# A change to a kernel

A Trainium2 kernel in Tile. Each change is traced through the code before it is run; then its result is given, and at the end why.

## The inputs

From the reference program:

~~~python
kernel_name = 'mk_decoder_postln_d1_seqx_r8_9e42a9'
~~~

The reference program's inputs, by name, type and shape:

~~~text
x: float32 [8, 128, 512]
ctx_4096: float32 [8, 128, 512]
L0_attn_scales_q: float32 [4, 4096]
L0_attn_scales_k: float32 [4, 1024]
L0_attn_scales_v: float32 [4, 1024]
L0_attn_scales_o: float32 [32, 512]
L0_attn_qw_q: int32 [512, 4096]
L0_attn_qw_k: int32 [512, 1024]
L0_attn_qw_v: int32 [512, 1024]
L0_attn_qw_o: int32 [4096, 512]
L0_xattn_Wq: float32 [512, 512]
L0_xattn_bq: float32 [512]
L0_xattn_Wk: float32 [512, 512]
L0_xattn_bk: float32 [512]
L0_xattn_Wv: float32 [512, 512]
L0_xattn_bv: float32 [512]
L0_ffn_weight: float32 [512, 512]
L0_ffn_lora_A: float32 [8, 512, 16]
L0_ffn_lora_B: float32 [8, 16, 512]
L0_ffn_gw1: float32 [32, 512]
L0_ffn_gb1: float32 [32]
L0_ffn_ln_gamma: float32 [32]
L0_ffn_ln_beta: float32 [32]
L0_ffn_gw2: float32 [8, 32]
L0_ffn_gb2: float32 [8]
~~~

## The kernel

This version passes the check below. Parts that the changes do not touch are left out, as marked.

~~~python
import math
from contextlib import ExitStack
import concourse.bass as bass
import concourse.tile as tile
from concourse import mybir
from concourse.bass import ts
from concourse.masks import make_causal_mask, make_identity
from concourse._compat import with_exitstack
F32 = mybir.dt.float32
F32R = mybir.dt.float32r
BF16 = mybir.dt.bfloat16
I32 = mybir.dt.int32
# ... lines 13 to 16 left out
P = 128
B, S, D = 8, 128, 512
N = B * S
KT = D // P
NH, NKV, HD = 32, 8, 128
REP = NH // NKV
COLS = (REP + 2) * HD
ZERO = 8.0
XH, XD = 16, 32
NE, R, TOPK = 8, 16, 2
GH = 4 * NE
FW = D + NE * R + GH
CAPACITY = int(3.0 * N / NE)
ALPHA = 1.0 / R
EPS = 1e-5
NEG = -1e30
HALF = 4
HN = HALF * S
LOAD = 10
# ... lines 36 to 41 stand in the diff
W_AT = (16, 17, 18, 23)
X_AT = (14, 15, 16, 17)
RAMP = 11
# ... lines 45 to 51 stand in the diff
SUM_ORDER = (0, 1, 2)
DIRECT = (6,)
FACTORS_AT = (1, 2)
WEIGH0_ON = 'vvgg'
WEIGH1_ON = 'vvgg'
LADD_AT = 4
GSUM_ON = 'g'
AV_SEQ = 'LAHXfNEJBWWhhGffKkfkMPWW'
GATES = ((0, 4, 'av'), (4, 2, 'sc'), (6, 1, 'po'), (7, 1, 'tr'))
# ... lines 61 to 63 left out
EVACUATE_ON = 'a'
LAST = (4, 5, 3, 0, 1, 2, 6, 7)
AGAIN = ((0, 'po'), (1, 'av'), (2, 'tr'))
END_SEQ = 'XefNPgfoTEfhGfOTfchusCfwppUUsFFfwpFDrFDfUrFDrFDFDFDDD'
SOFT_ON = 'v'
LOW_TURNS = ((0, 4, 'tr'), (4, 4, 'av'))
SPREADS = ((4, 2, 'v'), (0, 4, 'v'), (6, 2, 'g'))
WEIGHT_TURNS = ((0, 2, 'po'), (2, 4, 'av'), (6, 2, 'tr'))
# ... lines 72 to 78 stand in the diff
D_EXP = 3
D_NORM = 6
# ... lines 81 to 93 stand in the diff
S_EXP = 3
S_NORM = 7
# ... lines 96 to 105 stand in the diff
DELAYS = {
    "pl": (S_PL, D_PL),
    "cl": (S_CL, D_CL),
    "exp": (S_EXP, D_EXP),
    "norm": (S_NORM, D_NORM),
# ... lines 111 to 133 stand in the diff
def decoder_kernel(ctx: ExitStack, tc: tile.TileContext, a: dict, out: bass.AP):
    nc = tc.nc
    const = ctx.enter_context(tc.tile_pool(name="const", bufs=1))
    stat = ctx.enter_context(tc.tile_pool(name="stat", bufs=4))
    banks = ctx.enter_context(tc.tile_pool(name="banks", bufs=1, space=PSUM))
    def bank(tag, name, shape=(P, 512)):
        return banks.tile(
            list(shape), F32, tag=tag, name=name, bufs=BANKS[tag]
        )
    def pool(name, side="left", bufs=1):
        cm = tc.tile_pool(name=name, bufs=bufs, side=side)
        return cm, cm.__enter__()
    def close(cm):
# ... lines 147 to 162 stand in the diff
    def split(hi, lo, src, lo_engine=None):
        nc.scalar.copy(hi, src)
        (lo_engine or nc.vector).tensor_tensor(lo, src, f32(hi), ALU.subtract)
    def split2(hi, lo, src, n=1):
        nc.scalar.copy(hi, src)
        later(n, lambda: nc.vector.tensor_tensor(lo, src, f32(hi), ALU.subtract))
    def statistics(x, name, wait=0, aggregations=None, eps=None):
        st = stat.tile([P, 6], F32, tag="bn", name=f"bn_{name}")
# ... lines 171 to 173 left out
        def epsilon(engine):
            engine.tensor_scalar(rstd[:], mv[:, 1:2], EPS, None, ALU.add)
# ... lines 176 to 185 left out
        else:
            aggregations.append(aggregate)
        if aggregations is None:
            later(wait, power)
        else:
            aggregations.append(power)
        return mv, rstd
    def normalised(x, name):
# ... lines 194 to 198 left out
        nc.vector.tensor_scalar(rstd[:], mv[:, 1:2], EPS, None, ALU.add)
        nc.gpsimd.tensor_tensor(rstd[:], rstd[:], minus_half[:], ALU.pow)
        nmr = stat.tile([P, 1], F32, tag="nmr", name=f"nmr_{name}")
        nc.gpsimd.tensor_scalar(nmr[:], mv[:, 0:1], rstd[:], -1.0, ALU.mult, ALU.mult)
        return lambda: nc.scalar.activation(x, x, AF.Identity, scale=rstd[:], bias=nmr[:])
    def layernorm(dst, t, tag, wait=0):
        mv, rstd = statistics(acc[:, t, :], f"{tag}{t}", wait)
        return lambda: nc.vector.tensor_scalar(dst, acc[:, t, :], mv[:, 0:1], rstd[:], ALU.subtract, ALU.mult)
    delayed, slot, starting, instance = [], [0], [True], {}
    def later(n, f, projects=False):
        if slot[0] == 0 or n == 0:
            return f()
        delayed.append((slot[0] + n, f, projects))
    def delay(name):
        return DELAYS[name][0 if starting[0] else 1]
    def engine(name):
        n = instance[name] = instance.get(name, -1) + 1
        first = FIRST_ON[name]
        return nc.vector if (first[n] if n < len(first) else THEN_ON[name]) == "v" else nc.gpsimd
    def tick():
        slot[0] += 1
        due = sorted((d for d in delayed if d[0] <= slot[0]), key=lambda d: d[0])
        delayed[:] = [d for d in delayed if d[0] > slot[0]]
        for d in due:
            d[1]()
    def flush(of=(False, True)):
# ... lines 225 to 228 left out
    att_cm, att = pool("att")
    proj_cm, proj = pool("proj", "right")
    xp_cm, xp = pool("xp", "right")
    xh = xp.tile([P, KT, N], F32R, name="xh")
    xl = xp.tile([P, KT, N], F32R, name="xl")
    def load_qkv(g, w, kt):
        raw = proj.tile([P, COLS], I32, tag="raw", name=f"raw{g}_{kt}", bufs=3)
        nc.sync.dma_start(raw[:], a["qkv"][g, kt])
# ... lines 237 to 252 stand in the diff
        def whole(kt):
            if kt == 0:
                parts.append(bank("proj", f"ps{n}"))
            for i, (y, x) in enumerate(((w[:, kt, ts(j, HD)], xh), (w0_low(j)[:, kt, :], xh), (w[:, kt, ts(j, HD)], xl))):
                nc.tensor.matmul(
                    parts[0][:], y, x[:, kt, ts(hf, HN)], start=(kt == 0 and i == 0), stop=(kt == KT - 1 and i == 2)
                )
            if kt == KT - 1:
                nc.scalar.copy(dst, parts[0][:])
# ... lines 262 to 265 left out
        def group(kt):
            ps = bank("proj", f"ps{n}_{kt}")
            for i, x in enumerate((xh, xl)):
                nc.tensor.matmul(
                    ps[:], w[:, kt, ts(j, HD)], x[:, kt, ts(hf, HN)], start=(i == 0), stop=(i == 1)
                )
            sc = scales[:, g, j, kt : kt + 1]
            if kt == 0:
                p = proj.tile([P, HN], F32, tag="part", name=f"part{n}", bufs=4)
                nc.scalar.activation(p[:], ps[:], AF.Copy, scale=sc)
                parts.append(p)
            else:
                to = dst if kt == KT - 1 else parts[0][:]
                nc.vector.scalar_tensor_tensor(to, ps[:], sc, parts[0][:], ALU.mult, ALU.add)
# ... lines 280 to 282 left out
    def table(x):
        return x.unsqueeze(1).to_broadcast([P, HALF, S])
    def seqs(x):
        return x.rearrange("p (b s) -> p b s", b=HALF)
    def roped(g, hf, w, j, dst, m):
        n = f"{g}_{hf}_{j}"
        h = HD // 2
        x = proj.tile([P, HN], F32, tag="x", name=f"x{n}", bufs=3)
        def rope():
            sw = proj.tile([P, HN], F32, tag="sw", name=f"sw{n}", bufs=3)
            nc.sync.dma_start(sw[0:h], x[h:P])
            nc.sync.dma_start(sw[h:P], x[0:h])
            t = proj.tile([P, HN], F32, tag="t", name=f"t{n}", bufs=2)
            later(delay("cos"), lambda: engine("cos").tensor_tensor(seqs(t[:]), seqs(x[:]), table(cos_t[m]), ALU.mult), True)
# ... lines 297 to 322 stand in the diff
        for r in range(REP):
            nc.tensor.matmul(sc[:, r, :], t["q"][:, r, ts(j, S)], t["k"][:, ts(j, S)], start=True, stop=True)
        nmx = stat.tile([P, REP], F32, tag="nmx", name=f"nmx{n}")
        p = att.tile([P, REP, S], F32, tag="p", name=f"p{n}", bufs=LEAD + 1)
        for r in range(REP):
            nc.vector.tensor_tensor_reduce(
                out=p[:, r, :], in0=sc[:, r, :], in1=causal[:], scale=-1.0, scalar=3e38,
                op0=ALU.add, op1=ALU.min, accum_out=nmx[:, r : r + 1],
            )
        den = stat.tile([P, REP], F32, tag="den", name=f"den{n}")
        rden = stat.tile([P, REP], F32, tag="rden", name=f"rden{n}")
        def exponentials():
            for r in range(REP):
                nc.scalar.activation(
                    p[:, r, :], p[:, r, :], AF.Exp, scale=-1.0, bias=nmx[:, r : r + 1],
                    accum_out=den[:, r : r + 1],
                )
        def normalise():
            nc.vector.reciprocal(rden[:], den[:])
            nc.gpsimd.tensor_tensor(p[:], p[:], rden[:].unsqueeze(2).to_broadcast([P, REP, S]), ALU.mult)
        later(delay("exp"), exponentials)
        later(delay("norm"), normalise)
        return p
    def attention_turn(g, b, p):
        n = f"{g}_{b}"
# ... lines 348 to 393 stand in the diff
    def load_x(hf, k):
# ... lines 395 to 401 stand in the diff
    PIECES = [(slice(2 * i, 2 * i + 2), REP - 1, 2) for i in range(2)]
# ... lines 403 to 409 stand in the diff
        c = slice(j * HD, (j + m) * HD)
        nc.sync.dma_start(wraw[:, kts, c], wview[0][:, kts, c])
    def piece(x, n):
        return x.rearrange("p (k c) -> p k c", c=PIECES[n][2] * HD)
    def spread(n, tag):
        ps = bank(tag, f"spread{n}")[:, : sizes[n]]
        nc.tensor.matmul(ps, one_row, spread_w0[:1, starts[n] : starts[n + 1]], start=True, stop=True)
        return piece(ps, n)
    def load_spread(n0, n1):
        c = slice(starts[n0], starts[n1])
        nc.sync.dma_start(spread_w0[:, c], a["scales_first"][0, c].partition_broadcast(P))
    def scale_w0(n, scs):
        kts, j, m = PIECES[n]
        c = slice(j * HD, (j + m) * HD)
        x = piece(proj.tile([P, HN], F32, tag="part", name=f"scaled{n}", bufs=4)[:, : sizes[n]], n)
        nc.vector.scalar_tensor_tensor(x, wraw[:, kts, c], ZERO, scs, ALU.subtract, ALU.mult)
        nc.scalar.copy(w[:, kts, c], x)
        e = nc.vector if W0_ON[n] == "v" else nc.gpsimd
        if j + m <= REP:
            e.tensor_tensor(w0_q[:, kts, c], x, f32(w[:, kts, c]), ALU.subtract)
        else:
            for i in range(m):
                ci = slice(i * HD, (i + 1) * HD)
                e.tensor_tensor(w0_low(j + i)[:, kts, :], x[:, :, ci], f32(w[:, kts, ts(j + i, HD)]), ALU.subtract)
# ... lines 434 to 441 left out
    causal32 = proj.tile([P, P], F32, tag="x", name="causal32", bufs=3)
    make_causal_mask(nc, causal32, NEG)
    nc.vector.tensor_copy(causal[:], causal32[:])
    gw2 = const.tile([GH + 1, NE], F32, name="gw2")
    xb = {m: const.tile([P, KT], F32, name=f"xb{m}") for m in "kq"}
    rows = {"gb1": const.tile([P, GH], F32, name="row_gb1")}
    columns = {m: const.tile([GH, 1], F32, name=f"column_{m}") for m in ("gamma", "beta")}
    def load_small():
        nc.sync.dma_start(gw2[:], a["gw2T"])
        for m in "kq":
            nc.sync.dma_start(xb[m][:], a[f"b{m}T"])
        for m in columns:
            nc.sync.dma_start(columns[m][:], a[m])
# ... lines 455 to 477 stand in the diff
        bv_raw = att.tile([P, HN], F32, tag="k", name="bv_raw", bufs=2)[:2, :]
        nc.sync.dma_start(bv_raw, a["bv"].partition_broadcast(2))
        bias = kv.tile([2, D], F32R, name="bv_rows")
        both = kv.tile([2, P], F32R, name="both_rows")
        xk["cm"], work = pool("xwork", "right")
        c = xk["c"] = {
            m: [work.tile([P, HALF, KT, S], F32R, tag=f"c{m}{hf}", name=f"ctx{m}{hf}") for hf in range(2)] for m in "hl"
        }
        w = xk["w"]
        def bias_rows():
            nc.scalar.activation(both[:], ident[:2, :], AF.Copy, bias=1.0, scale=0.0)
            nc.scalar.copy(bias[:], bv_raw)
            nc.vector.tensor_tensor(bv_raw, bv_raw, f32(bias[:]), ALU.subtract)
            nc.vector.tensor_scalar(bias[:], f32(bias[:]), ident[:2, 0:1], None, ALU.mult)
            nc.vector.scalar_tensor_tensor(bias[:], bv_raw, ident[:2, 1:2], f32(bias[:]), ALU.mult, ALU.add)
        def context(hf, n):
            for kt in range(KT):
                x = (
                    c["h"][hf][:, :, kt, :],
                    c["l"][hf][:, :, kt, :],
                    seqs(xk[f"ctx{hf}"][:, kt, :]),
                    nc.gpsimd if kt % 2 else nc.vector,
                )
                later(n + 3 * kt, lambda x=x: split(*x))
        def keys(hf, o):
            half_c = {m: x[hf].rearrange("p b k s -> p k b s") for m, x in c.items()}
            def dst():
                if len(xk["kT"]) == hf:
                    xk["kT"].append(kv.tile([P, KT, HN], F32, tag=f"kT{hf}", name=f"xkT{hf}"))
                return xk["kT"][hf][:, o, :]
            return x_projection(dst, "k", w["k"], half_c, hf, o)
        def vals(t):
            bk = []
            hf, j = divmod(t, HALF)
            def part(kt):
                if kt == 0:
                    bk.append(bank("proj", f"pxv{t}"))
                for i, (x, y) in enumerate((("h", "h"), ("h", "l"), ("l", "h"))):
                    nc.tensor.matmul(
                        bk[0][:], c[x][hf][:, j, kt, :], w["v"][y][:, kt, :], start=(kt == 0 and i == 0), stop=False
                    )
                if kt == KT - 1:
                    nc.tensor.matmul(bk[0][:], both[:], bias[:], start=False, stop=True)
                    nc.scalar.copy(values_of(t), bk[0][:])
# ... lines 522 to 528 stand in the diff
                late.extend(keys(hf, o))
        for t in range(B):
            values_late.extend(vals(t))
        xk["work"], xk["kv"], xk["v"] = work, kv, []
# ... lines 533 to 539 stand in the diff
        bk = []
        def part(kt):
            if kt == 0:
                bk.append(bank("proj", f"px{m}{hf}_{o}"))
            ps = seqs(bk[0]) if m == "k" else bk[0]
            for i, (p, y) in enumerate((("h", "h"), ("h", "l"), ("l", "h"))):
                nc.tensor.matmul(
                    ps[:],
                    w[p][:, kt, ts(o, P)],
                    x[y][:, kt],
                    start=(kt == 0 and i == 0),
                    stop=(kt == KT - 1 and i == 2),
                )
            if kt == KT - 1:
                nc.scalar.activation(dst(), bk[0][:], AF.Identity, bias=xb[m][:, o : o + 1])
        return [lambda kt=kt: part(kt) for kt in range(KT)]
    qkv_w, o_w, halves = {0: w}, {0: wo}, {}
    def half(h):
        g, hf = divmod(h, 2)
        if g not in o_w:
            o_w[g] = new_o(g)
        return projections(g, hf, qkv_w[g], o_w[g])
    ctx.enter_context(tc.manual_schedule(engines=ORDERED))
    slot[0] = 1
    halves[0], units = half(0)
    probs = {}
    load_spread(last, last + 1)
    load_w0(last)
    load_x(1, 0)
    load_x(1, 1)
    scs = [spread(n, ("sc", "tr")[n]) for n in range(2)]
    scs += [piece(spread_w0[:, starts[n] : starts[n + 1]], n) for n in range(2, len(PIECES))]
    for n in range(2):
        scale_w0(n, scs[n])
    for kt in range(KT):
        split_x(0, kt)
    for i in range(2 * KT):
        units.pop(0)()
        tick()
        if i in W0_AT:
# ... lines 580 to 585 stand in the diff
    for i, u in enumerate(units, KT):
        tick()
# ... lines 588 to 594 stand in the diff
            b = PROBS_AT.index(i)
            probs[b] = attention_probs(0, b, halves[0])
        u()
        tick()
    units = more
    assert len(units) <= RAMP + WINDOW[3]
    turned, outs = {}, []
    steps = NKV * B
    def at(s):
        g, b = divmod(s, B)
        return g, b, halves[s // HALF]
    for s in range(steps):
        g, b, t = at(s)
        if s == STARTING:
            starting[0] = False
        w = (s + LEAD) % HALF
        if w == 0:
            h = (s + LEAD) // HALF + 1
            if h < 2 * NKV:
# ... lines 614 to 634 stand in the diff
        b0 = HALF - LEAD
        if b0 <= b < b0 + KT and g + 2 < NKV:
            if b == b0:
                qkv_w[g + 2] = new_qkv(g + 2)
            load_qkv(g + 2, qkv_w[g + 2], b - b0)
# ... lines 640 to 646 stand in the diff
            tick()
            if what == "p":
                done += 1
                n = len(now) * done // slots - len(now) * (done - 1) // slots
                start = len(now) * (done - 1) // slots
                for u in now[start : start + n]:
                    u()
            elif what == "T":
                turned[s] = attention_turn(g, b, probs.pop(s))
            elif what == "A":
# ... lines 657 to 668 stand in the diff
    e2_cm, e2 = pool("e2")
    xq_cm, xq = pool("xq")
    xr_cm, xr = pool("xr", "right")
    x1 = [
# ... lines 673 to 679 stand in the diff
        nc.sync.dma_start(raw[:], a["WqT"][ts(kt, P), :])
        return lambda: split(wq["h"][:, kt, :], wq["l"][:, kt, :], raw[:], nc.gpsimd)
    turn_n = [0]
    def other_bank(name, shape=(P, 512)):
        turn_n[0] += 1
        return bank(("sc", "tr", "av", "po")[turn_n[0] % 4], name, shape)
    def transposed(tr, t):
        for kt in range(KT):
            nc.tensor.transpose(tr[:, kt, :], acc[:, t, ts(kt, P)], ident[:])
        return tr
    wq_loads = []
    for t in range(B):
        n = VALUES_FIRST * (t + 1) // B - VALUES_FIRST * t // B
# ... lines 693 to 695 left out
        if wq_loads:
            wq_loads.pop(0)()
        if t < KT:
            wq_loads.append(load_wq(t))
        tr = transposed(other_bank(f"tr_x1{t}", (P, KT, S)), t)
        hf, c = t // HALF, ts(t % HALF, S)
        split(x1[hf]["h"][:, :, c], x1[hf]["l"][:, :, c], tr[:])
# ... lines 703 to 707 left out
    def scores_of(c):
        k = c // 4
        if k not in quads:
            memory = {4: (e2, "x1h"), 5: (e2, "x1l"), 6: (xk["work"], "cl0"), 7: (xk["work"], "cl1")}
            if k in memory:
                pl, tag = memory[k]
                quads[k] = pl.tile([P, 4, HALF, S], F32, tag=tag, name=f"E{k}")
            else:
                quads[k] = ep.tile([P, 4, HALF, S], F32, tag=f"E{k}", name=f"E{k}")
# ... lines 717 to 721 left out
    SIZES = (4,) * EARLY + LATE_GROUPS
    FIRST = [sum(SIZES[:i]) for i in range(GROUPS + 1)]
# ... lines 724 to 727 left out
    tops, lsum, sums, added, order, at_end = {}, [], {}, {}, list(SUM_ORDER), []
# ... lines 729 to 734 left out
    def add_up():
        while order and order[0] in sums:
            k = order[0]
            n, terms = sums[k]
# ... lines 739 to 777 left out
    def close_group(gi):
        c0, n = FIRST[gi], SIZES[gi]
        early, last = gi < EARLY, gi == GROUPS - 1
        direct = gi in DIRECT
        part = None if direct else ep.tile([P, HALF, S], F32, tag="part", name=f"part{gi}", bufs=1)
# ... lines 783 to 787 left out
        def add(i):
# ... lines 789 to 804 left out
        at = max(soft[1], soft[2])
# ... lines 806 to 841 left out
        for _ in range(POPS if chunk(hf, m, rg) >= 2 * XH - 4 else 1):
# ... lines 843 to 860 left out
    for hf in range(2):
# ... lines 862 to 879 left out
    fw = xk["work"].tile([P, KT, D], F32, tag="xwvh", name="fw")
    fg = fwp.tile([P, KT, FW - D], F32, name="fg")
    lb = fwp.tile([P, D], F32, name="lb")
    for kt in range(KT):
# ... lines 884 to 886 left out
    for kt in range(KT):
# ... lines 888 to 890 left out
    def open_ffn():
        nonlocal fp, tmp, h, hT, onehot, chosen, top, pr, rank, ones, orders, weights, earlier, minus_one
        cm, fp = pool("f")
        shared = xk["work"].tile([P, 2, B, S], F32, tag="ch1", name="tmp_hT")
# ... lines 895 to 909 left out
        weights = fp.tile([P, TOPK, B, NE], F32, name="weights")
# ... lines 911 to 918 left out
        of, other = (rank[:].unsqueeze(i).to_broadcast([P, NE, NE]) for i in (2, 1))
# ... lines 920 to 924 left out
    total = ep.tile([P, HALF, S], F32, tag="part", name="total", bufs=1)[:, : 1 + LATE, :]
# ... lines 926 to 931 left out
        hf, j = divmod(b, HALF)
# ... lines 933 to 939 left out
    def turn_x2(t):
        tr = transposed(bank("tr", f"tr_x2{t}", (P, KT, S)), t)
        x2f[t] = fp.tile([P, KT, S], F32, tag="x2f", name=f"x2f{t}", bufs=3)
        nc.scalar.copy(x2f[t][:], tr[:])
    def gate_in(t):
        ps = bank("av", f"pg{t}", (P, FW - D))
        for kt in range(KT):
# ... lines 947 to 952 left out
    def main_product(t, tag):
        def part(kt):
            if t not in outp:
                outp[t] = bank(tag, f"pf{t}")
            nc.tensor.matmul(
                outp[t][:], x2f[t][:, kt, :], fw[:, kt, :], start=(kt == 0), stop=False, skip_group_check=True
            )
        return [lambda kt=kt: part(kt) for kt in range(KT)]
    def gate_turn(t, n, tag):
        tr = bank(tag, f"trh{t}", (P, 4, S))
# ... lines 963 to 972 left out
    def gate_top(t, n, pg):
# ... lines 974 to 977 left out
        def choose(k):
            gates = second[:] if k else pg[:]
            oh, largest = onehot[:, k, t : t + n, :], top[:, k, t : t + n]
# ... lines 981 to 1001 left out
        def values():
            both = second[:]
            (nc.gpsimd if SOFT_ON == "g" else nc.vector).tensor_tensor(
                both, onehot[:, :, t, :], rank_tiles[0][:, 0].unsqueeze(1).to_broadcast([P, TOPK, NE]), ALU.mult
            )
            nc.vector.tensor_reduce(top[:, :, t], both, AX.X, ALU.add)
# ... lines 1008 to 1013 left out
    def gate_softmax(t, n):
        p0, p1 = (pr[:, k, t : t + n] for k in range(TOPK))
        engine = nc.gpsimd if t and SOFT_ON == "g" else nc.vector
# ... lines 1017 to 1038 left out
    def engine_of(m, on=WEIGH_ON):
# ... lines 1040 to 1047 left out
    x2f, apply, norm, fill, avs, pg = {}, {}, {}, [], {}, {}
    def cross_values(i):
        av = bank("sc", f"xav{i}", (P, KT, S))
        hf, j = divmod(i, HALF)
# ... lines 1052 to 1061 left out
        avs[i] = fwp.tile([P, KT, S], F32, tag="raw", name=f"avs{i}", bufs=KT)
        nc.scalar.copy(avs[i][:], av[:])
    def cross_residual(i):
        tr = bank("po", f"tr_av{i}", (P, KT, S))
        for m in range(KT):
            nc.tensor.transpose(tr[:, m, :], avs[i][:, m, :], ident[:])
        res = acc[:, i, :].rearrange("p (d h) -> p d h", h=XH)
        nc.vector.tensor_tensor(
            res, res, tr[:].rearrange("p m (g d) -> p d m g", g=4).rearrange("p d m g -> p d (m g)"), ALU.add
        )
        apply[i] = normalised(acc[:, i, :], f"x{i}")
    def evacuate(t):
        if EVACUATE_ON == "a":
            nc.scalar.copy(acc[:, t, :], outp.pop(t)[:])
        else:
            nc.vector.tensor_copy(acc[:, t, :], outp.pop(t)[:])
    def gate(k, what):
# ... lines 1079 to 1081 left out
        elif what == "H":
            pg[k] = gate_top(t, n, gate_out(t, n, tag))
        else:
            pg[k].pop(0)()
    def step(what, i, state):
        if what == "L" and i - 1 in apply:
            apply.pop(i - 1)()
        elif what == "W" and i + 2 < B:
            m = state["w"] = state.get("w", -1) + 1
            weigh(i + 2, m, engine_of(m))
        elif what == "A" and i < B:
            cross_values(i)
        elif what == "B" and i < B:
            cross_residual(i)
        elif what == "X" and i:
            turn_x2(i - 1)
        elif what == "P" and i:
            norm[i - 1] = gate_in(i - 1)
        elif what == "N" and norm:
            norm.pop(min(norm))()
        elif (what == "G" and i == GATE_IN) or (what in "Hh" and i == GATE_IN + 1):
            gate(0, what)
        elif what == "M" and i == B - 1:
            apply.pop(i)()
        elif what == "k" and i == B - 1:
            gate(1, "h")
        elif what in "JK" and i == B - 1:
            gate(1, "GH"["JK".index(what)])
        elif what == "E" and i in EVACUATE:
            evacuate(EVACUATE.index(i))
        elif what == "f" and fill:
            fill.pop(0)()
    for i in range(B):
        state = {}
        for what in AV_SEQ:
            step(what, i, state)
# ... lines 1118 to 1124 stand in the diff
    allowed = fp.tile([P, TOPK, NE], F32, name="allowed")
    counts = []
    def count():
        if not counts:
            gate(3, "h")
            counts.append(bank("tr", "pcount", (P, TOPK, NE)))
            nc.tensor.matmul(counts[0][:], ones[:], earlier[:], start=True, stop=False)
            for t in range(LATE_SOFT, B - 1):
                nc.tensor.matmul(counts[0][:], ones[:], onehot[:, :, t, :], start=False, stop=False)
            return
        pc, t = counts[0], B - 1
        nc.tensor.matmul(pc[:], ones[:], onehot[:, :, t, :], start=False, stop=True)
        nc.vector.tensor_scalar(allowed[:], pc[:], float(CAPACITY), ALPHA, ALU.is_le, ALU.mult)
    def weight(t, n):
        nc.vector.tensor_tensor(
            weights[:, :, t : t + n, :],
            chosen[:, :, t : t + n, :],
            allowed[:].unsqueeze(2).to_broadcast([P, TOPK, n, NE]),
            ALU.mult,
        )
    def spread_weight(t, n, on):
        x, y = (weights[:, k, t : t + n, :].unsqueeze(3).to_broadcast([P, n, NE, R]) for k in range(TOPK))
        (nc.gpsimd if on == "g" else nc.vector).tensor_tensor(spread_out[:, t : t + n], x, y, ALU.add)
    def turn_low(n, size, tag):
        tr = bank(tag, f"trt{n}", (P, size, S))
        for i in range(size):
            nc.tensor.transpose(tr[:, i, :], tmp[:, LAST[n + i], :], ident[:])
        nc.scalar.copy(lows[:, n : n + size, :], tr[:])
    def turn_weight(n, size, tag):
        tr = bank(tag, f"trw{n}", (P, size, S))
        for i in range(size):
            nc.tensor.transpose(tr[:, i, :], shared_low[:, 1, LAST[n + i], :], ident[:])
        nc.vector.tensor_tensor(allowed_low[:, n : n + size, :], lows[:, n : n + size, :], tr[:], ALU.mult)
    def again(t, tag):
        outp[t] = bank(tag, f"pa{t}")
        nc.tensor.matmul(outp[t][:], ident[:], acc[:, t, :], start=True, stop=False, skip_group_check=True)
    def finish(n):
        t = LAST[n]
        whole = t in outp
        ps = outp[t] if whole else bank("tr", f"pl{t}")
        nc.tensor.matmul(ps[:], allowed_low[:, n, :], lb[:], start=not whole, stop=True, skip_group_check=True)
        y = ps[:]
        if not whole:
            y = acc[:, t, :]
            nc.vector.tensor_tensor(y, y, ps[:], ALU.add)
        mine = []
        mv, rstd = statistics(y, f"f{t}", aggregations=mine, eps=nc.vector if n >= B - 2 else None)
        while aggregations:
            aggregations.pop(0)()
        if n % 3 == 0:
            o = fp.tile([P, D], F32, tag="x2f", name=f"o{t}", bufs=3)
        else:
            o = fwp.tile([P, D], F32, tag="raw", name=f"o{t}", bufs=KT)
# ... lines 1178 to 1196 left out
    ends, before, aggregations = list(range(B)), [], []
    for what in END_SEQ:
# ... lines 1199 to 1214 left out
        elif what in "go":
# ... lines 1216 to 1218 left out
        elif what in "eE":
# ... lines 1220 to 1222 left out
        elif what in "cC":
# ... lines 1224 to 1234 left out
        elif what == "U":
            weight_turns.pop(0)()
        elif what in "FQ":
            while LAST[ends[0]] == 7 and fill:
                fill.pop(0)()
            if more:
                assert LAST[ends[0]] not in [t for t, _ in AGAIN] or LAST[ends[0]] in outp
            before.append(finish(ends.pop(0)))
            while what == "F" and aggregations:
                aggregations.pop(0)()
        elif what == "D":
            while len(before) == 1 and aggregations:
                aggregations.pop(0)()
            before.pop(0)()
# ... lines 1249 to 1251 left out
    close(xk["cm"])
    close(xk["kvcm"])
    close(e2_cm)
def kernel(**inputs):
# ... lines 1256 to 1259 left out
    def flatT(x):
        return x.reshape(-1, x.shape[-1]).T
    inv_freq = (1.0 / np.float32(10000.0) ** (np.arange(0, HD, 2, dtype=np.float32) / np.float32(HD))).astype(
# ... lines 1263 to 1265 left out
    cos, sin = np.cos(freqs), np.sin(freqs)
    cos, sin = np.concatenate([cos, cos]), np.concatenate([-sin, sin])
    scale = np.float32(1.0 / math.sqrt(HD))
    def by_head(x, heads):
        x = x.reshape(-1, P, NKV, heads * HD)
        return x.transpose(2, 0, 1, 3)
    def scales_by_head(x, heads):
        return x.reshape(KT, NKV, heads, HD).transpose(3, 1, 2, 0)
    def first_scales():
        q, k, v = (i[f"L0_attn_scales_{m}"][:, : n * HD] for m, n in (("q", REP), ("k", 1), ("v", 1)))
        early = np.concatenate([q[:, (REP - 1) * HD :], k], axis=1)
        return np.concatenate([x.reshape(-1) for x in (early, q[:, : (REP - 1) * HD], v)])[None]
    laid_out = {
        "x": i["x"],
        "xT": flatT(i["x"]),
        "ctxT": flatT(i["ctx_4096"]),
        "tables": np.stack([cos, cos * scale, sin, sin * scale], axis=1),
        "qkv": np.concatenate(
            [by_head(i[f"L0_attn_qw_{m}"], n) for m, n in (("q", REP), ("k", 1), ("v", 1))], axis=3
        ),
        "scales_first": first_scales(),
        "scales_qkv": np.concatenate(
# ... lines 1288 to 1294 stand in the diff
        "bqT": i["L0_xattn_bq"].reshape(KT, P).T,
        "bkT": i["L0_xattn_bk"].reshape(KT, P).T,
        "bv": i["L0_xattn_bv"],
        "fw": np.concatenate(
            [
                i["L0_ffn_weight"].T,
                i["L0_ffn_lora_A"].transpose(1, 0, 2).reshape(D, NE * R),
                i["L0_ffn_gw1"].T,
# ... lines 1303 to 1305 left out
        "loraB": i["L0_ffn_lora_B"].reshape(NE * R, D),
# ... lines 1307 to 1317 left out
    out = nc.dram_tensor("out", (B, S, D), F32, kind="ExternalOutput").ap()
# ... lines 1319 to 1322 left out
~~~

## The check

Each version is built for the chip and then run in the instruction-level simulator with its race detector on. The run must end, and the outputs must be finite and agree with the reference within bounds. A version can fail by a data race, a semaphore race, a deadlock, NaN or inf, wrong values, a read of memory that it has not written, or a refusal by the build. The simulator fills memory that was never written with NaN and refuses most reads of bytes that still belong to an earlier tile. Tile gives a tile its slot at its first write; tiles of one tag take their slots in the order in which the code first writes them, while other ready work may be reordered; a deadlock over slots is found when the kernel is built. The race detector takes semaphore waits and drains, with what follows from them, as order. Queue order serves between TensorE's matmuls and transposes, except in the row-tile case below; on another engine it does not order a compute instruction's write after an earlier compute instruction's read, whatever the distance. It also counts as data races, when nothing orders them, two engines on one PSUM bank and 32-partition quadrant, reads included; two matmuls from different row tiles of one tiling mode into one bank and quadrant; and two Pool instructions in which different Q7 cores both read or both write the same 16 partitions, the cores being counted from each operand's start partition. A wait on an engine's compute instruction covers its earlier compute instructions. Most reads of SBUF or PSUM bytes last written under another tensor's name are refused, padding included.

## Change 1, to the kernel above

~~~diff
--- before.py
+++ after.py
@@ -36,6 +36,8 @@
 OTHERS = {mybir.EngineType.DVE, mybir.EngineType.Activation, mybir.EngineType.Pool}
 ORDERED = OTHERS | {mybir.EngineType.PE}
 LEAD = 2
+LATE_UNITS = 4
+ATT_END = 'OOKOOXKOOXKOOXKOOXKOOKOOKOOKKKKKXKXKXKXK'
 PROBS_AT = (24, 28)
 AHEAD = 12
 O_AT = (11, 13, 23, 25)
@@ -45,7 +47,7 @@
 XL_ON = 'gvgv'
 VALUES_FIRST = 12
 VALUES_AT = (3, 3, 3, 3, 3, 3, 2)
-SCORE_BANKS = ('sc', 'tr', 'av', 'po', 'proj', 'proj')
+SCORE_BANKS = ('sc', 'tr', 'av', 'po', 'out', 'proj')
 EARLY_AT = 8
 POPS = 2
 LATE_GROUPS = (4, 4)
@@ -72,7 +74,10 @@
 APPLY_ON = 'ppppppav'
 WEIGH_ON = 'vvgg'
 FIRST_WEIGHED = (2, 0, 3, 1)
-SEQUENCE = 'TppApOVpOpOp'
+SEQUENCE = 'TpOpApOVpOpOp'
+OUT_LANES = ('po', 'out')
+END_LANES = ('po', 'out', 'sc', 'av')
+TINY = 1e-25
 WINDOW = (8, 7, 6, 3)
 D_PL = 2
 D_CL = 3
@@ -81,13 +86,11 @@
 D_COS = 4
 D_SIN = 10
 D_Q = 10
-D_ACC = 0
+D_OUT = 1
 D_STAT = 3
 D_POW = 3
 D_APPLY = 8
 D_W = 6
-D_OH = 3
-D_OL = 6
 D_VT = 6
 S_PL = 3
 S_CL = 5
@@ -96,10 +99,8 @@
 S_COS = 3
 S_SIN = 10
 S_Q = 10
-S_ACC = 0
+S_OUT = 1
 S_W = 6
-S_OH = 3
-S_OL = 8
 S_VT = 6
 S_LOAD = 11
 STARTING = 1
@@ -111,23 +112,20 @@
     "cos": (S_COS, D_COS),
     "sin": (S_SIN, D_SIN),
     "q": (S_Q, D_Q),
-    "acc": (S_ACC, D_ACC),
+    "out": (S_OUT, D_OUT),
     "w": (S_W, D_W),
-    "oh": (S_OH, D_OH),
-    "ol": (S_OL, D_OL),
     "vt": (S_VT, D_VT),
     "load": (S_LOAD, LOAD),
 }
 FC = 'vvvvvvvvvv'
 FQ = 'vgggvggggv'
 FS = 'gvvvvvvvvv'
-FO = 'gggg'
 W0_ON = 'ggvgvgv'
 W0_AT = (1, 2, 3, 6, 7)
 XL0_ON = 'vvvg'
-FIRST_ON = {"cos": FC, "q": FQ, "sin": FS, "ol": FO}
-THEN_ON = {"cos": "v", "q": "g", "sin": "g", "ol": "g"}
-BANKS = {"proj": 4, "sc": 1, "tr": 1, "av": 1, "po": 1}
+FIRST_ON = {"cos": FC, "q": FQ, "sin": FS}
+THEN_ON = {"cos": "v", "q": "g", "sin": "g"}
+BANKS = {"proj": 3, "out": 1, "sc": 1, "tr": 1, "av": 1, "po": 1}
 def f32(ap):
     return ap.bitcast(F32)
 @with_exitstack
@@ -147,16 +145,18 @@
         cm.__exit__(None, None, None)
     ident = const.tile([P, P], F32, name="ident")
     make_identity(nc, ident)
-    acc = const.tile([P, B, D], F32, name="acc")
+    accT = const.tile([P, KT, N], F32, name="accT")
+    acc = None
     first = stat.tile([P, 1], F32, tag="first", name="first", bufs=1)
     causal = const.tile([P, P], BF16, name="causal")
     tables = const.tile([P, 4, S], F32, name="tables")
     cos_t = {m: tables[:, i, :] for i, m in enumerate("kq")}
     sin_t = {m: tables[:, 2 + i, :] for i, m in enumerate("kq")}
     scales = const.tile([P, NKV, REP + 2, KT], F32, name="scales")
+    ratios = const.tile([P, KT, NH], F32, name="ratios")
     minus_half = const.tile([P, 1], F32, name="minus_half")
     nc.gpsimd.memset(minus_half[:], -0.5)
-    row0 = acc[0:1].rearrange("p b d -> p (b d)")
+    row0 = accT[0:1].rearrange("p k n -> p (k n)")
     one_row = row0[:, KT * COLS : KT * COLS + P]
     nc.gpsimd.memset(one_row, 1.0)
     nc.scalar.activation(first[:], minus_half[:], AF.Exp)
@@ -237,16 +237,10 @@
         for i in range(2):
             c = ts(i, COLS // 2)
             later(delay("load") + delay("w") * i, lambda c=c: nc.scalar.activation(w[:, kt, c], raw[:, c], AF.Copy, bias=-ZERO), True)
-    def load_o(g, woh, wol, i):
+    def load_o(g, wo, i):
         raw = proj.tile([P, D], I32, tag="oraw", name=f"oraw{g}_{i}", bufs=2)
-        sc = proj.tile([P, D], F32, tag="osc", name=f"osc{g}_{i}", bufs=2)
         nc.sync.dma_start(raw[:], a["qw_o"][ts(g * REP + i, P), :])
-        nc.sync.dma_start(sc[:], a["scales_o"][g * REP + i, :].partition_broadcast(P))
-        w = proj.tile([P, D], F32, tag="ow", name=f"ow{g}_{i}", bufs=2)
-        hi, lo = woh[:, i, :], wol[:, i, :]
-        later(delay("load"), lambda: nc.vector.scalar_tensor_tensor(w[:], raw[:], ZERO, sc[:], ALU.subtract, ALU.mult), True)
-        later(delay("load") + delay("oh"), lambda: nc.scalar.copy(hi, w[:]), True)
-        later(delay("load") + delay("ol"), lambda: engine("ol").tensor_tensor(lo, w[:], f32(hi), ALU.subtract), True)
+        later(delay("load"), lambda: nc.scalar.activation(wo[:, i, :], raw[:], AF.Copy, bias=-ZERO), True)
     def projection(g, hf, w, j, dst, then=None):
         n = f"{g}_{hf}_{j}"
         parts = []
@@ -297,26 +291,25 @@
             later(delay("sin"), lambda: engine("sin").tensor_tensor(seqs(sw[:]), seqs(sw[:]), table(sin_t[m]), ALU.mult), True)
             later(delay("q"), lambda: engine("q").tensor_tensor(dst, t[:], sw[:], ALU.add), True)
         return projection(g, hf, w, j, x[:], rope)
-    def values(g, hf, w, vh, vl):
+    def values(g, hf, w, v):
         n = f"{g}_{hf}"
         x = proj.tile([P, HN], F32, tag="x", name=f"xv{n}", bufs=3)
         def turn():
             tr = bank("tr", f"trv{n}", (P, HALF, HD))
             for t in range(HALF):
                 nc.tensor.transpose(tr[:, t, :], x[:, ts(t, S)], ident[:])
-            split2(vh[:], vl[:], tr[:])
+            nc.scalar.copy(v[:], tr[:])
         return projection(g, hf, w, REP + 1, x[:], lambda: later(delay("vt"), turn, True))
     def projections(g, hf, w, wo):
         n = f"{g}_{hf}"
         q = att.tile([P, REP, HN], F32, tag="q", name=f"q{n}", bufs=2)
         k = att.tile([P, HN], F32, tag="k", name=f"k{n}", bufs=2)
-        vh = att.tile([P, HALF, HD], F32R, tag="vh", name=f"vh{n}", bufs=2)
-        vl = att.tile([P, HALF, HD], F32R, tag="vl", name=f"vl{n}", bufs=2)
+        v = att.tile([P, HALF, HD], F32, tag="v", name=f"v{n}", bufs=2)
         units = roped(g, hf, w, REP, k[:], "k")
         for r in (REP - 1, *range(REP - 1)):
             units += roped(g, hf, w, r, q[:, r, :], "q")
-        units += values(g, hf, w, vh, vl)
-        return {"q": q, "k": k, "vh": vh, "vl": vl, "wo": wo}, units
+        units += values(g, hf, w, v)
+        return {"q": q, "k": k, "v": v, "wo": wo}, units
     def attention_probs(g, b, t):
         j, n = b % HALF, f"{g}_{b}"
         sc = bank("sc", f"sc{n}", (P, REP, S))
@@ -348,46 +341,67 @@
         tr = bank("tr", f"tr{n}", (P, REP, S))
         for r in range(REP):
             nc.tensor.transpose(tr[:, r, :], p[:, r, :], ident[:])
-        ph = att.tile([P, REP, S], F32R, tag="ph", name=f"ph{n}", bufs=2)
-        pl = att.tile([P, REP, S], F32R, tag="pl", name=f"pl{n}", bufs=2)
-        split2(ph[:], pl[:], tr[:], delay("pl"))
-        return ph, pl
-    def attention_values(g, b, t, ph, pl):
+        pt = att.tile([P, REP, S], F32, tag="pt", name=f"pt{n}", bufs=2)
+        nc.scalar.copy(pt[:], tr[:])
+        return pt
+    def attention_values(g, b, t, pt):
         j, n = b % HALF, f"{g}_{b}"
         av = bank("av", f"av{n}", (P, REP, S))
-        terms = ((t["vh"], ph), (t["vl"], ph), (t["vh"], pl))
-        for i, (v, pt) in enumerate(terms):
-            nc.tensor.matmul(av[:], v[:, j, :], pt[:], start=(i == 0), stop=(i == 2))
-        ch = att.tile([P, REP, S], F32R, tag="ch", name=f"ch{n}", bufs=2)
-        cl = att.tile([P, REP, S], F32R, tag="cl", name=f"cl{n}", bufs=2)
-        split2(ch[:], cl[:], av[:], delay("cl"))
-        return ch, cl
-    def attention_out(g, b, t, ch, cl):
-        woh, wol = t["wo"]
-        po = []
-        def part(i, c, w):
-            if i == 0:
-                po.append(bank("po", f"po{g}_{b}"))
-            for r in range(REP):
+        nc.tensor.matmul(av[:], t["v"][:, j, :], pt[:], start=True, stop=True)
+        if j == 0:
+            for m in "hl":
+                t["c" + m] = att.tile([P, REP, HN], F32R, tag="c" + m, name=f"c{m}{n}", bufs=2)
+        split2(t["ch"][:, :, ts(j, S)], t["cl"][:, :, ts(j, S)], av[:], delay("cl"))
+    def scale_ratios():
+        sign, inverse = (proj.tile([P, KT, NH], F32, tag="t", name=f"ratio{m}", bufs=2) for m in range(2))
+        nc.vector.tensor_scalar(sign[:], ratios[:], 0.0, 2.0, ALU.is_ge, ALU.mult)
+        nc.vector.tensor_scalar(sign[:], sign[:], -1.0, None, ALU.add)
+        nc.vector.tensor_scalar(ratios[:], ratios[:], 0.0, TINY, ALU.abs_max, ALU.max)
+        nc.vector.tensor_tensor(ratios[:], ratios[:], sign[:], ALU.mult)
+        nc.vector.reciprocal(inverse[:], ratios[:])
+        r, i = (x[:].rearrange("p k (g r) -> p k g r", r=REP) for x in (ratios, inverse))
+        for k in range(KT):
+            nc.vector.tensor_tensor(r[:, k, :, : REP - 1], r[:, k, :, : REP - 1], i[:, k, :, 1:], ALU.mult)
+    def attention_out(g, hf, t, lanes):
+        sums = {}
+        def part(c, r):
+            if r == 0:
+                sums[c] = bank(lanes[c % len(lanes)], f"po{g}_{hf}_{c}")
+            ps = sums[c]
+            for i, m in enumerate("hl"):
                 nc.tensor.matmul(
-                    po[0][:], c[:, r, :], w[:, r, :], start=(r == 0 and i == 0), stop=(r == REP - 1 and i == 2)
+                    ps[:], t["wo"][:, r, ts(c, P)], t["c" + m][:, r, :],
+                    start=(r == 0 and i == 0), stop=(i == 1), skip_group_check=True,
                 )
-            if i == 2:
-                later(delay("acc"), lambda: nc.vector.tensor_tensor(acc[:, b, :], acc[:, b, :], po[0][:], ALU.add))
-                if g == NKV - 1:
-                    n = delay("acc") + D_STAT
-                    def normalise():
-                        later(D_APPLY, layernorm(acc[:, b, :], b, "a", D_POW))
-                    later(n, normalise)
-        return [lambda i=i, c=c, w=w: part(i, c, w) for i, (c, w) in enumerate(((ch, woh), (ch, wol), (cl, woh)))]
+            sc = ratios[:, c, g * REP + r : g * REP + r + 1]
+            to = accT[:, c, ts(hf, HN)]
+            if r < REP - 1 and n > 2 and c % 2:
+                nc.vector.tensor_scalar(ps[:], ps[:], sc, None, ALU.mult)
+            elif r < REP - 1:
+                later(delay("out"), lambda: nc.scalar.activation(ps[:], ps[:], AF.Copy, scale=sc))
+            elif g == 0:
+                later(delay("out"), lambda: nc.scalar.activation(to, ps[:], AF.Copy, scale=sc))
+            else:
+                later(
+                    delay("out"),
+                    lambda: nc.vector.scalar_tensor_tensor(to, ps[:], sc, to, ALU.mult, ALU.add),
+                )
+        n = len(lanes)
+        return [lambda c=c, r=r: part(c, r) for c0 in range(0, KT, n) for r in range(REP) for c in range(c0, c0 + n)]
+    def turn_out(b, tag):
+        tr = bank(tag, f"tro{b}", (P, KT, P))
+        for c in range(KT):
+            nc.tensor.transpose(tr[:, c, :], accT[:, c, ts(b, S)], ident[:])
+        nc.vector.tensor_tensor(acc[:, b, :], acc[:, b, :], tr[:].rearrange("p k n -> p (k n)"), ALU.add)
+        later(D_STAT, lambda: later(D_APPLY, layernorm(acc[:, b, :], b, "a", D_POW)))
     def new_qkv(g):
         return proj.tile([P, KT, COLS], F32R, tag="w", name=f"w{g}", bufs=2)
     def new_o(g):
-        return tuple(att.tile([P, REP, D], F32R, tag=f"wo{m}", name=f"wo{m}{g}", bufs=2) for m in "hl")
+        return att.tile([P, REP, D], F32R, tag="wo", name=f"wo{g}", bufs=2)
     w, wo = new_qkv(0), new_o(0)
     wraw = proj.tile([P, KT, COLS], I32, tag="w", name="wraw", bufs=2)
     xraw = [
-        att.tile([P, KT, HN], F32, tag=tag, name=f"xraw{hf}", bufs=2) for hf, tag in enumerate(("q", "woh"))
+        att.tile([P, KT, HN], F32, tag=tag, name=f"xraw{hf}", bufs=2) for hf, tag in enumerate(("q", "wo"))
     ]
     xview = a["xT"].rearrange("(k p) n -> p k n", p=P)
     wview = a["qkv"].rearrange("g k p c -> g p k c")
@@ -395,7 +409,7 @@
         nc.sync.dma_start(xraw[hf][:, ts(k, 2), :], xview[:, ts(k, 2), ts(hf, HN)])
     def split_x(hf, kt):
         split(xh[:, kt, ts(hf, HN)], xl[:, kt, ts(hf, HN)], xraw[hf][:, kt, :], nc.gpsimd if (XL0_ON, XL_ON)[hf][kt] == "g" else None)
-    w0_q = att.tile([P, REP, D], F32R, tag="wol", name="w0_q", bufs=2)
+    w0_q = att.tile([P, REP, D], F32R, tag="ch", name="w0_q", bufs=2)
     w0_kv = proj.tile([P, KT, 2 * HD], F32R, name="w0_kv")
     def w0_low(j):
         return w0_q[:, :, ts(j, HD)] if j < REP else w0_kv[:, :, ts(j - REP, HD)]
@@ -403,7 +417,7 @@
     PIECES += [(slice(i, i + 1), 0, REP - 1) for i in range(KT)] + [(slice(0, KT), REP + 1, 1)]
     sizes = [(k.stop - k.start) * m * HD for k, _, m in PIECES]
     starts = [sum(sizes[:n]) for n in range(len(PIECES) + 1)]
-    spread_w0 = acc[:].rearrange("p b d -> p (b d)")
+    spread_w0 = accT[:].rearrange("p k n -> p (k n)")
     nc.sync.dma_start(spread_w0[:1, : starts[2]], a["scales_first"][:, : starts[2]])
     def load_w0(n):
         kts, j, m = PIECES[n]
@@ -455,23 +469,30 @@
         nc.sync.dma_start(rows["gb1"][:], a["gb1"].partition_broadcast(P))
     late, values_late = [], []
     xk = {"w": {}}
-    def stage(m, tag):
-        raw = xk["raw" + m] = att.tile([P, KT, D], F32, tag=tag, name=f"xwraw{m}", bufs=2)
+    def stage(m, pool, tag):
+        raw = xk["raw" + m] = pool.tile([P, KT, D], F32, tag=tag, name=f"xwraw{m}", bufs=2)
         nc.sync.dma_start(raw[:], a[f"W{m}T"].rearrange("(k p) n -> p k n", p=P))
-    def weights(m, work, n):
+    def weights(m, work, n, step, projects=False):
         w = xk["w"][m] = {p: work.tile([P, KT, D], F32R, tag=f"xw{m}{p}", name=f"xw{m}{p}") for p in "hl"}
         for kt in range(KT):
-            c = w["h"][:, kt, :], w["l"][:, kt, :], xk["raw" + m][:, kt, :], nc.gpsimd
-            later(n + 4 * kt, lambda c=c: split(*c))
+            later(
+                n + step * kt,
+                lambda kt=kt: split(w["h"][:, kt, :], w["l"][:, kt, :], xk["raw" + m][:, kt, :], nc.gpsimd),
+                projects,
+            )
     def open_keys():
         close(xp_cm)
         xk["wcm"], work = pool("xwk")
-        weights("k", work, 2)
+        weights("k", work, 1, 3, True)
         raw = xk["ctx0"] = att.tile([P, KT, HN], F32, tag="q", name="ctxraw0", bufs=2)
         nc.sync.dma_start(raw[:], a["ctxT"].rearrange("(k p) n -> p k n", p=P)[:, :, ts(0, HN)])
     def open_cross():
         close(proj_cm)
+        nonlocal acc
         xk["kvcm"], kv = pool("xkv", "right")
+        acc = kv.tile([P, B, D], F32, name="acc")
+        for b in range(B):
+            nc.sync.dma_start(acc[:, b, :], a["x"][b])
         xk["kT"] = [kv.tile([P, KT, HN], F32, tag=f"kT{hf}", name=f"xkT{hf}") for hf in range(1)]
         raw = xk["ctx1"] = kv.tile([P, KT, HN], F32, tag="kT1", name="ctxraw1")
         nc.sync.dma_start(raw[:], a["ctxT"].rearrange("(k p) n -> p k n", p=P)[:, :, ts(1, HN)])
@@ -522,7 +543,7 @@
             return [lambda kt=kt: part(kt) for kt in range(KT)]
         context(0, 1)
         context(1, 16)
-        weights("v", work, 26)
+        weights("v", work, 26, 4)
         later(44, bias_rows)
         for hf in range(2):
             for o in range(KT):
@@ -533,7 +554,7 @@
     def values_of(t):
         hf, j = divmod(t, HALF)
         if len(xk["v"]) == hf:
-            pl, tag = ((xk["kv"], "v"), (xk["work"], "ch0"))[hf]
+            pl, tag = ((e2, "v"), (xk["work"], "ch0"))[hf]
             xk["v"].append(pl.tile([P, HALF, D], F32, tag=tag, name=f"xv{hf}"))
         return xk["v"][hf][:, j, :]
     def x_projection(dst, m, w, x, hf, o):
@@ -580,6 +601,7 @@
             n = W0_AT.index(i) + 2
             scale_w0(n, scs[n])
     nc.sync.dma_start(scales[:], a["scales_qkv"])
+    nc.sync.dma_start(ratios[:], a["scales_o"])
     qkv_w[1] = new_qkv(1)
     halves[1], more = half(1)
     units, more = units + more[:AHEAD], more[AHEAD:]
@@ -588,7 +610,7 @@
         if i in X_AT:
             split_x(1, X_AT.index(i))
         if i in O_AT:
-            load_o(0, *wo, O_AT.index(i))
+            load_o(0, wo, O_AT.index(i))
         if i in W_AT:
             load_qkv(1, qkv_w[1], W_AT.index(i))
         if i in PROBS_AT:
@@ -614,21 +636,21 @@
                 halves[h], units = half(h)
             else:
                 units = []
-        if s < B // 2:
-            for i in range(2 * s, 2 * s + 2):
-                nc.sync.dma_start(acc[:, i, :], a["x"][i])
+        if s == 1:
+            scale_ratios()
         if s == B:
             load_small()
         if s == steps - 7:
-            stage("k", "woh")
-            stage("v", "wol")
+            stage("k", proj, "w")
         if s == steps - 6:
             open_keys()
         if s == steps - 5:
             flush((True,))
             open_cross()
+        if s == steps - 4:
+            stage("v", att, "wo")
         if not units and s >= steps - 4:
-            now, late = late[:8], late[8:]
+            now, late = late[:LATE_UNITS], late[LATE_UNITS:]
         else:
             n = WINDOW[w] if s else RAMP
             now, units = units[:n], units[n:]
@@ -640,7 +662,7 @@
         if b in (1, 2, 5, 7) and g + 1 < NKV:
             if g + 1 not in o_w:
                 o_w[g + 1] = new_o(g + 1)
-            load_o(g + 1, *o_w[g + 1], (1, 2, 5, 7).index(b))
+            load_o(g + 1, o_w[g + 1], (1, 2, 5, 7).index(b))
         slots = SEQUENCE.count("p")
         done = 0
         for i, what in enumerate(SEQUENCE):
@@ -657,12 +679,24 @@
                 if s + LEAD < steps:
                     probs[s + LEAD] = attention_probs(*at(s + LEAD))
             elif what == "V":
-                ctx_s = attention_values(g, b, t, *turned.pop(s))
+                attention_values(g, b, t, turned.pop(s))
             elif outs:
                 outs.pop(0)()
-        outs = attention_out(g, b, t, *ctx_s)
-    for u in outs:
-        u()
+        if b % HALF == HALF - 1:
+            outs += attention_out(g, b // HALF, t, OUT_LANES if s + 1 < steps else END_LANES)
+    ends = [0]
+    def turn_next():
+        turn_out(ends[0], "tr")
+        ends[0] += 1
+    for what in ATT_END:
+        tick()
+        if what == "O":
+            outs.pop(0)()
+        elif what == "K":
+            late.pop(0)()
+        else:
+            turn_next()
+    assert not outs and not late
     flush()
     close(xk["wcm"])
     close(att_cm)
@@ -673,7 +707,7 @@
         {m: p.tile([P, KT, HN], F32R, tag=f"x1{m}", name=f"x1{m}{hf}") for m in "hl"}
         for hf, p in enumerate((e2, xq))
     ]
-    qT = xq.tile([P, KT, N], F32, name="xqT")
+    qT = accT
     wq = {m: xq.tile([P, KT, D], F32R, name=f"xwq{m}") for m in "hl"}
     def load_wq(kt):
         raw = xr.tile([P, D], F32, tag="raw", name=f"xwraw{kt}", bufs=2)
@@ -1118,7 +1152,7 @@
         while fill:
             fill.pop(0)()
         if i:
-            fill.extend(main_product(i - 1, "proj"))
+            fill.extend(main_product(i - 1, "out" if i == 4 else "proj"))
     shared_low = ep.tile([P, 2, B, S], F32, tag="E0", name="low")
     lows, spread_out = shared_low[:, 0], shared_low[:, 1].rearrange("p t (e r) -> p t e r", r=R)
     allowed_low = ep.tile([P, B, S], F32, tag="E1", name="allowed_low")
@@ -1288,7 +1322,7 @@
             [scales_by_head(i[f"L0_attn_scales_{m}"], n) for m, n in (("q", REP), ("k", 1), ("v", 1))], axis=2
         ),
         "qw_o": i["L0_attn_qw_o"],
-        "scales_o": i["L0_attn_scales_o"],
+        "scales_o": i["L0_attn_scales_o"].reshape(NH, KT, P).transpose(2, 1, 0),
         "WqT": i["L0_xattn_Wq"].T,
         "WkT": i["L0_xattn_Wk"].T,
         "WvT": i["L0_xattn_Wv"].T,
~~~

### Trace

1. The hunks in order.
- Constants: LATE_UNITS and ATT_END are new; SCORE_BANKS uses 'out'; SEQUENCE has four O; OUT_LANES, END_LANES, TINY and the "out" delay are added; "acc", "oh", "ol" go. BANKS: proj 4 to 3, out 1.
- const: acc becomes accT [P, 4, 1024]; ratios [P, 4, 32] is added; row0 and spread_w0 alias accT.
- load_o writes one tile of tag "wo" on ScalarE, unscaled. Values use one fp32 tile "v". Probabilities use one "pt".
- attention_values fills ch/cl [P, 4, 512], one pair per half. scale_ratios is new. attention_out takes a half, 16 units; turn_out is new.
- new_o gives one tile, tag "wo", bufs 2. xraw1 takes "wo"; w0_q takes "ch".
- stage, weights, open_keys and open_cross: acc moves to the kv pool and x is loaded there; stage k uses tag "w", stage v uses tag "wo". The first v half moves to e2.
- Before the main loop: the ratios DMA; in it: scale_ratios at s = 1, outs extended every fourth step; after it: the ATT_END tail. qT = accT. The main product of tile 3 uses "out". scales_o has a new host layout.

2. PSUM budget: 3 + 1 + 1 + 1 + 1 + 1 = 8 banks. The core has eight, so BANKS fits.

3. Are the output units drained in time? SEQUENCE 'TpOpApOVpOpOp' has O at indices 2, 6, 9, 11: four per step. attention_out returns KT * REP = 16 units. After s = 3 outs holds 16; steps 4 to 7 pop all of them; s = 7 adds 16 more. No backlog forms. ATT_END holds 16 O and 8 X.

4. Does the scaling by ratios compute the right sum? ratios[r] becomes s_r / s_{r+1} for r < 3 through `r[:, k, :, : REP - 1] * i[:, k, :, 1:]`, and r = 3 keeps s_3. The chain ((p0·s0/s1 + p1)·s1/s2 + ...)·s3 is right. The host layout reshape(NH, KT, P).transpose(2, 1, 0) gives [P, KT, NH], as `ratios[:, c, g * REP + r]` indexes.

5. Does a matmul add onto data that ScalarE wrote back into PSUM? The PSUM page of the Trainium skill states that ScalarE writes leave has_written alone, and that a matmul without first_mm adds where the bit is set. The start matmul at r = 0 set the bit on all 512 columns. The bank is private to the sum, so nothing clears the bits in between. ScalarE writing 4-byte fp32 to PSUM is legal.

6. Tag "ch": w0_q takes one slot, ch of half 0 the other. ch of half 1 is first written at s = 4, V. Readers of w0_q are the group 0 q projections, whose last results feed probabilities of half 1 at s = 2. Half 2 comes at s = 8, V (index 7). Half 0's units were popped in s = 4 to 7, so its slot is free. This tag holds.

7. Tag "wo", bufs 2. First writes in order: xraw1 (load_x(1, ...)), wo0 (load_o at O_AT), wo1 (s = 1, 2, 5, 7), wo2. xraw1's last read is split_x(1, 3) at i = 17, before wo1's write, so wo1 gets its slot. At wo2's first write, wo0 and wo1 hold the two slots. Who still reads wo0?
- `t["wo"][:, r, ts(c, P)]` is read when a unit is popped. Halves 0 and 1 both hold wo0. Half 1's units enter outs at the end of s = 7 and are popped in s = 8 to 11.
- With lanes ('po', 'out') the order is s = 8: c 0, 1 with r 0, 1; s = 9: c 0, 1 with r 2, 3; s = 10: c 2, 3 with r 0, 1; s = 11: c 2, 3 with r 2, 3.
- The last reader of wo0 is therefore the unit c = 3, r = 3 at index 11 of s = 11.

8. When is wo2 written? `if b in (1, 2, 5, 7) and g + 1 < NKV` is met at g = 1, b = 1, which is s = 9. `load_o(g + 1, o_w[g + 1], 0)` queues `nc.scalar.activation(wo[:, i, :], raw[:], AF.Copy, bias=-ZERO)` at slot + 10, as LOAD = 10. The tick at index i brings slot + i + 1, so it is issued at index 9 of s = 9, before that index's O. This is its first write, so it needs a slot then.
- Before the change the units for a step were popped in the next step. wo0's last reader was at s = 8, ahead of this write. Now the reader trails it by two steps.

9. Can ScalarE's write simply wait for TensorE to reach s = 11? ORDERED contains Activation and PE, and `tc.manual_schedule(engines=ORDERED)` keeps their written order. Followed forward:
- index 9 of s = 9 pops c = 0, r = 3 into the "po" bank. For g == 0 its evacuation is `later(delay("out"), lambda: nc.scalar.activation(to, ps[:], AF.Copy, scale=sc))`, one tick later, hence behind the wo2 write on ScalarE.
- index 2 of s = 10 pops c = 2, r = 0, which takes a new tile of tag "po", bufs 1. It needs that evacuation done.
- The units of s = 11 that free wo0 sit behind it on TensorE.
So ScalarE's wo2 write waits for wo0's release, the release waits for TensorE's s = 11 matmuls, these wait for the "po" bank, and the bank waits for a ScalarE instruction behind the wo2 write. The cycle is closed.

10. Can another path break the cycle? The `n > 2 and c % 2` branch to VectorE needs four lanes; n is 2 here. g is 0 for this half, so the last r also goes to ScalarE. Reordering does not help, since both engines are in ORDERED. flush is not called near s = 9, and new_o gives exactly two slots. Even with evacuation aside, the r = 0, 1, 2 rescalings of c = 2, 3 are ScalarE instructions too.

11. The remaining places. stage("v", att, "wo") is at s = 60, after wo6's last unit at s = 59, so that reuse is in order. acc is loaded by DMA in open_cross before turn_out reads it in the tail. ratios is loaded before scale_ratios at s = 1. The matmul of t["v"] and pt is fp32 on both sides; the c/wo matmul is F32R on both. SBUF in att: the second wo tag frees 16 KiB, pt for ph/pl 4, v for vh/vl 4, while ch/cl grow by 24, so net about zero; ratios adds 512 bytes and proj loses osc and ow. No growth is visible there.

12. Weighing: arithmetic, banks, the "ch" tag and the ratios layout hold. The "wo" slot cycle at s = 9 is fixed by written order and holds on every schedule. A deadlock over slots is found at the build, ahead of any value or race. The forecast is a deadlock with ScalarE's first write of wo2 waiting for wo0.

Verdict before the run: it deadlocks (chance of passing: 5 in 100).

### Result

The version deadlocked.

~~~text
DeadlockException: Deadlock detected!
Tile raw3_3_1530 (needed by I-1531, InstDMACopy from kernel.py::236) is waiting for a slot of tag 'raw' of pool 'proj' (bufs=3); all of that tag's slots are held by raw3_0_1256, raw3_1_1355, raw3_2_1441.
Tile oraw2_2_1532 (needed by I-1533, InstDMACopy from kernel.py::242) is waiting for a slot of tag 'oraw' of pool 'proj' (bufs=2); all of that tag's slots are held by oraw2_0_1186, oraw2_1_1258.
Tile wo2_1185 (needed by I-1232, InstActivation from kernel.py::243) is waiting for a slot of tag 'wo' of pool 'att' (bufs=2); all of that tag's slots are held by wo0_91, wo1_541.
Tile po0_1_2_1272 (needed by I-1273, InstMatmult from kernel.py::372) is waiting for a slot of tag 'po' of pool 'banks' (bufs=1); all of that tag's slots are held by po0_1_0_1115.
If the tiles on a line above must be live at the same time, raise bufs= for their tag or give some of them another tag.
  line 1353, in kernel: with tile.TileContext(nc) as tc:
~~~

## Trying a fix

Steps 7 to 9 already found this fault. `wo2_1185`, needed by ScalarE's I-1232, waits while `wo0_91` and `wo1_541` hold `bufs=2`; `po0_1_2_1272` is c = 2, r = 0 at s = 10. The `raw3_3` and `oraw2_2` lines follow from stalled ScalarE. Loads must start after b = 3; a third slot costs 8 KiB.

~~~diff
--- before.py
+++ after.py
@@ -660,8 +660,8 @@
                 qkv_w[g + 2] = new_qkv(g + 2)
             load_qkv(g + 2, qkv_w[g + 2], b - b0)
-        if b in (1, 2, 5, 7) and g + 1 < NKV:
+        if b >= HALF and g + 1 < NKV:
             if g + 1 not in o_w:
                 o_w[g + 1] = new_o(g + 1)
-            load_o(g + 1, o_w[g + 1], (1, 2, 5, 7).index(b))
+            load_o(g + 1, o_w[g + 1], b - HALF)
         slots = SEQUENCE.count("p")
         done = 0
~~~

The first write of wo2 moves to index 9 of s = 12, after wo0's last unit at index 11 of s = 11, and the same spacing holds for every later group. The last load is issued in b = 7, before the new tile's first reader at b = 4 of the next group. Two oraw slots still suffice and no space is added. What remains is a second fault after s = 9, in the tail or in the SBUF total, that the deadlock hid. Chance of passing: 75 in 100.

The patched version was refused by the build.

~~~text
DOES NOT COMPILE: (TensorScalarPtr: I-534)Source Kernel "kernel:"File "kernel.py",line 359 [INTERNAL_ERROR] [NCC_IXCG864] ISA check failed
 6# 0x000055E8DAC1F59B in bin/walrus_driver
[cut]
~~~

### A second try, on top of the first

The first fault is gone: the build passed the slot check and stopped in code generation, where a fault that the deadlock hid now shows. The message names `TensorScalarPtr` I-534 at line 359 and is cut after the stack; it does not say which field failed. The deadlock message put the matmul of `attention_out` at line 372. Counting 13 lines back gives 359, the line of `scale_ratios` that passes `0.0, TINY, ALU.abs_max, ALU.max`. The `is_ge` and `mult` line, 357, is the same kind of instruction and is not named, so the likely culprit is `abs_max` or its pairing with `max`. The change added that line. A repair has to give max(|x|, TINY) without `abs_max`. `sign` already holds 1 or -1, so multiplying by it gives |x| exactly, and a lone `max` supplies the floor.

~~~diff
--- before.py
+++ after.py
@@ -357,5 +357,6 @@
         nc.vector.tensor_scalar(sign[:], ratios[:], 0.0, 2.0, ALU.is_ge, ALU.mult)
         nc.vector.tensor_scalar(sign[:], sign[:], -1.0, None, ALU.add)
-        nc.vector.tensor_scalar(ratios[:], ratios[:], 0.0, TINY, ALU.abs_max, ALU.max)
+        nc.vector.tensor_tensor(ratios[:], ratios[:], sign[:], ALU.mult)
+        nc.vector.tensor_scalar(ratios[:], ratios[:], TINY, None, ALU.max)
         nc.vector.tensor_tensor(ratios[:], ratios[:], sign[:], ALU.mult)
         nc.vector.reciprocal(inverse[:], ratios[:])
~~~

Both new instructions use forms that the kernel already has, a `tensor_tensor` with `mult` and a `tensor_scalar` with one immediate, so code generation should accept them. The values are unchanged: |x| by a factor of 1 or -1 is exact, zero takes the sign 1, and the last product restores the sign. No tile or space is added. What remains is a further refusal, or a race or wrong value in the simulator, which has not yet run. Chance of passing: 77 in 100.

The patched version passed the check.

The run confirms both patches together: the build accepts the code and the simulator's check passes; the patched version was not run on a chip. The load hunk cures the deadlock, since wo2 is now first written after wo0's last unit in the written order. The wo loads sit in four consecutive steps, from b = 4. That is enough, but the first try's "Loads must start after b = 3" was not shown to be necessary: a load at b = 3 would first write wo2 at index 9 of s = 11, behind the last rescaling that wo0's readers need, at index 7. The hidden fault was in `scale_ratios`, called at s = 1, not after s = 9, in the tail or in the SBUF total, as the first try expected. The second hunk keeps the values. Whether `abs_max` alone or its pairing with `max` was refused stays unproven.

## Why change 1 failed

The deciding rule is in the stated check: a tile takes its slot at its first write. So with two slots, the tile two after the old one in the same tag must not, while the tile between them still holds its slot, be first written, on an engine in `ORDERED`, ahead of an evacuation on that engine that the old tile's last readers need. Before the change each step's output units were popped in the next step, so the same load condition was safe: wo0 had its last reader at s = 8.

The second fault has its rule in code generation: an operation or pair of operations in one `tensor_scalar` must pass the ISA check of the build. Multiplying by the sign and then taking a lone `max` gives the same values in forms that pass.

On a chip. The build stops while the instructions are being ordered, so no program exists and nothing reaches a chip.

The trace in hindsight. The forecast was right, and steps 7 to 9 decided it and hold. The recount agrees: 13 ticks per step, O at 2, 6, 9 and 11, 16 units per half, 16 O and 8 X in `ATT_END`, and a net of zero in `att` (16 + 4 + 4 freed, 24 added). The trace missed a second fault: step 4 checks the algebra of the ratios but not whether the build accepts the instruction with `ALU.abs_max, ALU.max`, and the deadlock hid it. The patched version passed, with the accumulation in PSUM left as the change wrote it, which bears out the sum of steps 4 and 5 within the check's bounds.

To carry over. When work that reads a double-buffered weight tile is batched and spread over later steps, recompute its last reader against the first write two tiles later, and check whether that write precedes, on an engine with fixed order, an evacuation which the readers need. A deadlock found first can hide an instruction that code generation refuses, so check new operations and operation pairs too.
